# A change to a kernel

A Trainium2 kernel in Tile. Each change is traced through the code before it is run; then its result is given, and at the end why.

## The inputs

From the reference program:

~~~python
kernel_name = 'mk_xattn_ffn_d2_seqx_r4_e822e7'
~~~

The reference program's inputs, by name, type and shape:

~~~text
x: float32 [16, 512, 256]
ctx_1024: float32 [16, 64, 256]
mask_SxS2_bk0: bool [512, 64]
mask_BxS2_bk1: bool [16, 64]
L0_xattn_Wq: float32 [256, 256]
L0_xattn_bq: float32 [256]
L0_xattn_Wk: float32 [256, 256]
L0_xattn_bk: float32 [256]
L0_xattn_Wv: float32 [256, 256]
L0_xattn_bv: float32 [256]
L0_xattn_Wo: float32 [256, 256]
L0_xattn_bo: float32 [256]
L0_ffn_Wr: float32 [256, 8]
L0_ffn_br: float32 [8]
L0_ffn_W_up: float32 [4, 256, 682]
L0_ffn_b_up: float32 [4, 682]
L0_ffn_W_down: float32 [8, 682, 256]
L0_ffn_b_down: float32 [8, 256]
L1_xattn_wq: float32 [256, 256]
L1_xattn_bq: float32 [256]
L1_xattn_wk: float32 [256, 256]
L1_xattn_bk: float32 [256]
L1_xattn_wv: float32 [256, 256]
L1_xattn_bv: float32 [256]
L1_xattn_wo: float32 [256, 256]
L1_xattn_bo: float32 [256]
L1_ffn_Wg: float32 [8, 256, 256]
L1_ffn_Wu: float32 [8, 256, 256]
L1_ffn_Wd: float32 [8, 256, 256]
L1_ffn_Wr: float32 [256, 8]
L1_ffn_temperature: float32 [1]
~~~

## The kernel

This version passes the check below.

~~~python
import math
from contextlib import ExitStack
import numpy as np
import concourse.bass as bass
import concourse.tile as tile
from concourse import mybir
from concourse.masks import make_identity
from concourse._compat import with_exitstack
F32 = mybir.dt.float32
F32R = mybir.dt.float32r
F16 = mybir.dt.float16
BF16 = mybir.dt.bfloat16
I32 = mybir.dt.int32
U8 = mybir.dt.uint8
AF = mybir.ActivationFunctionType
ALU = mybir.AluOpType
AX = mybir.AxisListType
PSUM = bass.MemoryType.PSUM
DRAM = bass.MemoryType.DRAM
P = 128
B, S, D = 16, 512, 256
SK = 64
H, HD = 16, 16
NP = H // 2
VW = 2 * HD + 2
NT = B * S
NJ = S // P
NC = D // P
NE = 8
CAP = NT // NE
F0 = 682
FC = 114
FCH = [(i * FC, min(FC, F0 - i * FC)) for i in range((F0 + FC - 1) // FC)]
NF = len(FCH)
FLAST = FCH[-1][1]
ROW = D + NE
I1 = 256
EPS = 1e-5
NEG = -100000000.0
BIG = 1e30
KR = 96
KM = 4
ESH = 15 * math.log(2.0)
GOLDEN_CENTER = 1.0 / math.e
GOLDEN_LOWER = 0.5 - math.log(4.0 / 3.0)
GOLDEN_UPPER = 0.5
def bc(ap, axis, shape):
    return ap.unsqueeze(axis).to_broadcast(shape)
@with_exitstack
def xattn_moe_kernel(ctx: ExitStack, tc: tile.TileContext, a: dict, out: bass.AP):
    nc = tc.nc
    const = ctx.enter_context(tc.tile_pool(name="const", bufs=1))
    dram = ctx.enter_context(tc.tile_pool(name="dram", bufs=1, space=DRAM))
    x1_d = dram.tile([NT, D], F32, name="x1_d")
    h1_d = dram.tile([NT, ROW], F32, name="h1_d")
    w1_d = dram.tile([NE, P, 3 * 2 * NC * I1], F32, name="w1_d")
    k_d = [dram.tile([2, D, B * SK], F32, name=f"k_d{n}") for n in range(2)]
    nm_d = [dram.tile([B, 32, S], F32, name=f"nm_d{n}") for n in range(2)]
    ident = const.tile([P, P], F32, name="ident")
    make_identity(nc, ident)
    esh = const.tile([P, 1], F32, name="esh")
    nc.gpsimd.memset(esh, ESH)
    neg = const.tile([P, 1], F32, name="neg")
    nc.gpsimd.memset(neg, NEG)
    ones2 = const.tile([32, 2, SK], F32, name="ones2")
    nc.gpsimd.memset(ones2, 1.0)
    nc.gpsimd.affine_select(
        out=ones2, in_=ones2, pattern=[[-2, 2], [0, SK]], compare_op=ALU.is_ge,
        fill=0.0, base=0, channel_multiplier=1,
    )
    nc.gpsimd.affine_select(
        out=ones2, in_=ones2, pattern=[[2, 2], [0, SK]], compare_op=ALU.is_ge,
        fill=0.0, base=1, channel_multiplier=-1,
    )
    ksts, vbds = [], []
    for i in range(2):
        k = const.tile([P, NP, 2 * SK], F32R, name=f"kst{i}")
        nc.vector.memset(k.bitcast(F32), 0.0)
        nc.vector.tensor_copy(
            k[KR:P], bc(ones2.rearrange("r i k -> r (i k)"), 1, [32, NP, 2 * SK])
        )
        ksts.append(k)
        v = const.tile([P, NP, 3, VW], BF16, name=f"vbd{i}")
        nc.vector.memset(v, 0.0)
        nc.vector.memset(v[0:64, :, 0, HD : HD + 1], 1.0)
        nc.vector.memset(v[64:128, :, 0, VW - 1 : VW], 1.0)
        vbds.append(v)
    lay = {}
    def layer(n, pool):
        w = {}
        for k in "qo":
            for s in "hl":
                w[k + s] = pool.tile([P, NC, D], F32R, name=f"w{k}{s}{n}")
        w["v3"] = pool.tile([P, B // 2, 3, D], BF16, name=f"v3{n}")
        w["bq"] = pool.tile([P, NC], F32, name=f"bq{n}")
        w["bo"] = pool.tile([P, D], F32, name=f"bo{n}")
        lay[n] = w
    def products(ps, pairs):
        last = len(pairs) - 1
        for i, ((lh, ll), (rh, rl)) in enumerate(pairs):
            nc.tensor.matmul(ps, lhsT=lh, rhs=rl, start=(i == 0), stop=False)
            nc.tensor.matmul(ps, lhsT=ll, rhs=rh, start=False, stop=False)
            nc.tensor.matmul(ps, lhsT=lh, rhs=rh, start=False, stop=(i == last))
    def layernorm(wk, x, h, act):
        st = wk.tile([P, NJ, 6], F32, tag="ln_st", name="ln_st")
        mv = wk.tile([P, NJ, 2], F32, tag="ln_mv", name="ln_mv")
        ve = wk.tile([P, NJ], F32, tag="ln_ve", name="ln_ve")
        rs = wk.tile([P, NJ], F32, tag="ln_rs", name="ln_rs")
        t = wk.tile([P, NJ], F32, tag="ln_t", name="ln_t")
        for j in range(NJ):
            nc.vector.bn_stats(st[:, j, :], x[:, j, :])
        for j in range(NJ):
            nc.vector.bn_aggr(mv[:, j, :], st[:, j, :])
        v = nc.vector
        v.tensor_scalar(ve, mv[:, :, 1], EPS, None, ALU.add)
        v.tensor_scalar(
            rs.bitcast(I32), ve.bitcast(I32), -0.5, float(0x5F3759DF), ALU.mult, ALU.add
        )
        for _ in range(3):
            v.scalar_tensor_tensor(t, rs, -0.5, rs, ALU.mult, ALU.mult)
            v.tensor_tensor(t, t, ve, ALU.mult)
            v.scalar_tensor_tensor(rs, t, 1.5, rs, ALU.add, ALU.mult)
        if act:
            v.scalar_tensor_tensor(t, mv[:, :, 0], -1.0, rs, ALU.mult, ALU.mult)
            for j in range(NJ):
                nc.scalar.activation(
                    h[:, j, :], x[:, j, :], AF.Identity, bias=t[:, j : j + 1], scale=rs[:, j : j + 1]
                )
        else:
            for j in range(NJ):
                nc.vector.tensor_scalar(
                    h[:, j, :], x[:, j, :], mv[:, j, 0:1], rs[:, j : j + 1], ALU.subtract, ALU.mult
                )
    def split_ps(hi, lo, ps):
        nc.scalar.copy(hi, ps)
        nc.vector.tensor_tensor(lo, ps, hi, ALU.subtract)
    def attention(n, b, wk, bank, x, acc, opt):
        w = lay[n]
        kst, vbd = ksts[b % 2], vbds[b % 2]
        for i in range(2):
            for q, s in enumerate((0, 0, 1)):
                r = 32 * q + 16 * i
                nc.sync.dma_start(
                    out=kst[r : r + 16, :, bass.ts(i, SK)].bitcast(F32),
                    in_=k_d[n][s, :, bass.ts(b, SK)].rearrange("(q i d) k -> i d q k", i=2, d=HD)[i],
                )
        h = wk.tile([P, NJ, D], F32, tag="h", name="h")
        layernorm(wk, x, h, opt["act"])
        nc.gpsimd.tensor_tensor(acc, x, bc(w["bo"], 1, [P, NJ, D]), ALU.add)
        yield
        hT = [wk.tile([P, NC, S], F32R, tag=f"hT{s}", name=f"hT{s}") for s in "hl"]
        for c in range(NC):
            ps = bank("hT")
            for j in range(NJ):
                nc.tensor.transpose(ps[:, bass.ts(j, P)], h[:, j, bass.ts(c, P)], ident)
            split_ps(hT[0][:, c, :], hT[1][:, c, :], ps)
            yield
        q = [wk.tile([P, NC, S], F32R, tag=f"q{s}", name=f"q{s}") for s in "hl"]
        for m in range(NC):
            ps = bank("q")
            products(ps, [
                ((w["qh"][:, c, bass.ts(m, P)], w["ql"][:, c, bass.ts(m, P)]), (hT[0][:, c, :], hT[1][:, c, :]))
                for c in range(NC)
            ])
            bq = w["bq"][:, m : m + 1]
            nc.scalar.activation(q[0][:, m, :], ps, AF.Identity, bias=bq)
            nc.vector.scalar_tensor_tensor(q[1][:, m, :], ps, bq, q[0][:, m, :], ALU.add, ALU.subtract)
            yield
        T = wk.tile([P, NP, S], F32R, tag="T", name="T")
        Tv = T.rearrange("r (m k) t -> r m k t", k=4)
        for i, s in enumerate((0, 1, 0)):
            for k in range(4):
                nc.sync.dma_start(
                    out=Tv[bass.ts(i, 32), :, k, :].bitcast(F32), in_=q[s][bass.ts(k, 32)].bitcast(F32)
                )
        rows = bass.ts(b % 2, SK)
        vsrc = w["v3"][rows, b // 2].rearrange("k t (q i d) -> k i q t d", i=2, d=HD)
        nc.vector.tensor_copy(vbd[0:64, :, :, 0:HD], vsrc[:, 0])
        nc.vector.tensor_copy(vbd[64:128, :, :, HD + 1 : VW - 1], vsrc[:, 1])
        hidden, penT = None, None
        if n == 1:
            hidden, pen = opt["hidden"](wk, b)
            ps = bank("pen")
            for j in range(NJ):
                nc.tensor.transpose(ps[:, bass.ts(j, P)], pen[:, j].rearrange("p i k -> p (i k)"), ident)
            penT = wk.tile([P, S], F32, tag="penT", name="penT")
            nc.scalar.copy(penT, ps)
        yield
        yield
        mx = wk.tile([P, NJ, H], F32, tag="mx", name="mx")
        nm = wk.tile([P, NJ, 2, 2, NP], F32R, tag="nm", name="nm")
        for j in range(NJ):
            for g in range(2):
                sc = bank("sc")
                for k in range(4):
                    p = 4 * g + k
                    nc.tensor.matmul(
                        sc[:, bass.ts(k, P)], lhsT=T[:KR, p, bass.ts(j, P)], rhs=kst[:KR, p, :],
                        start=True, stop=True,
                    )
                scv = sc.rearrange("p (h k) -> p h k", k=SK)
                if n == 1:
                    nc.vector.copy_predicated(
                        scv, bc(hidden[:, j, :], 1, [P, 8, SK]), bc(neg, 2, [P, 8, SK])
                    )
                nc.vector.tensor_reduce(mx[:, j, bass.ts(g, 8)], scv, AX.X, ALU.max)
                yield
        for i in range(2):
            m = mx.rearrange("p j (q i) -> p i j q", i=2)[:, i]
            nc.vector.tensor_scalar(nm[:, :, i, 0, :], m, -1.0, None, ALU.mult)
        for i in range(2):
            m = mx.rearrange("p j (q i) -> p i j q", i=2)[:, i]
            nc.vector.scalar_tensor_tensor(nm[:, :, i, 1, :], m, -1.0, nm[:, :, i, 0, :], ALU.mult, ALU.subtract)
        ps = bank("nm")
        for j in range(NJ):
            nc.tensor.transpose(
                ps[:32, bass.ts(j, P)], nm[:, j].rearrange("p i s q -> p (i s q)").bitcast(F32), ident
            )
        nmT = wk.tile([32, S], F32, tag="nmT", name="nmT")
        nc.scalar.copy(nmT, ps[:32, :])
        nc.sync.dma_start(out=nm_d[n][b], in_=nmT)
        nc.sync.dma_start(
            out=T[KR : KR + KM].bitcast(F32), in_=nm_d[n][b].rearrange("(r q) t -> r q t", q=NP)
        )
        yield
        yield
        yield
        eh = wk.tile([P, NP, S], F16, tag="eh", name="eh")
        el = wk.tile([P, NP, S], F16, tag="el", name="el")
        for p in range(NP):
            ps = bank("sT")
            nc.tensor.matmul(ps, lhsT=kst[: KR + KM, p, :], rhs=T[: KR + KM, p, :], start=True, stop=True)
            e = wk.tile([P, S], F32, tag="e", name="e", bufs=3)
            if n == 1:
                nc.vector.scalar_tensor_tensor(e, ps, 0.0, penT, ALU.min, ALU.add)
                nc.scalar.activation(e, e, AF.Exp, bias=esh)
            else:
                nc.scalar.activation(e, ps, AF.Exp, bias=esh)
            opt["copy_e"](eh[:, p, :], e)
            nc.gpsimd.tensor_tensor(el[:, p, :], e, eh[:, p, :], ALU.subtract)
            yield
        yield
        for jj in range(NJ // 2):
            o = wk.tile([P, 2, D], F32, tag="o", name="o")
            for k in range(2):
                j = 2 * jj + k
                js = bass.ts(j, P)
                ov = o[:, k, :].rearrange("p (h d) -> p h d", d=HD)
                if opt["wide"]:
                    for g in range(2):
                        av = bank("av")[:, : 4 * 3 * VW].rearrange("p (q w) -> p q w", q=4)
                        for i in range(4):
                            p = 4 * g + i
                            vb = vbd[:, p].rearrange("k t w -> k (t w)")
                            nc.tensor.matmul(av[:, i], lhsT=eh[:, p, js], rhs=vb, start=True, stop=False)
                            nc.tensor.matmul(
                                av[:, i, : 2 * VW], lhsT=el[:, p, js], rhs=vb[:, : 2 * VW], start=False, stop=True
                            )
                        avv = av.rearrange("p q (t i d) -> p t q i d", t=3, i=2)
                        rc = wk.tile([P, 8], F32, tag="rc", name="rc")
                        og = ov[:, bass.ts(g, 8), :]
                        og4 = og.rearrange("p (q i) d -> p q i d", i=2)
                        nc.vector.reciprocal(rc.rearrange("p (q i) -> p q i", i=2), avv[:, 0, :, :, HD])
                        nc.vector.tensor_copy(og4, avv[:, 2, :, :, :HD])
                        nc.vector.tensor_tensor(og4, avv[:, 1, :, :, :HD], og4, ALU.add)
                        nc.vector.tensor_tensor(og4, avv[:, 0, :, :, :HD], og4, ALU.add)
                        nc.vector.tensor_tensor(og, og, bc(rc, 2, [P, 8, HD]), ALU.mult)
                        yield
                else:
                    av = bank("av")
                    for p in range(NP):
                        terms = [(eh, 2), (el, 1), (eh, 1), (el, 0), (eh, 0)]
                        for i, (t, v) in enumerate(terms):
                            nc.tensor.matmul(
                                av[:, bass.ts(p, VW)], lhsT=t[:, p, js], rhs=vbd[:, p, v, :],
                                start=(i == 0), stop=(i == len(terms) - 1),
                            )
                    avv = av[:, : H * (HD + 1)].rearrange("p (h d) -> p h d", d=HD + 1)
                    rc = wk.tile([P, H], F32, tag="rc", name="rc")
                    nc.vector.reciprocal(rc, avv[:, :, HD])
                    nc.vector.tensor_tensor(ov, avv[:, :, 0:HD], bc(rc, 2, [P, H, HD]), ALU.mult)
                    yield
            yield
            ps = bank("oT")
            for k in range(2):
                for c in range(NC):
                    nc.tensor.transpose(ps[:, bass.ts(2 * k + c, P)], o[:, k, bass.ts(c, P)], ident)
            oT = [wk.tile([P, 2 * NC, P], F32R, tag=f"oT{s}", name=f"oT{s}") for s in "hl"]
            split_ps(oT[0].rearrange("p a t -> p (a t)"), oT[1].rearrange("p a t -> p (a t)"), ps)
            yield
            ps = bank("o")
            for k in range(2):
                products(ps[:, bass.ts(k, D)], [
                    ((oT[0][:, 2 * k + c, :], oT[1][:, 2 * k + c, :]), (w["oh"][:, c, :], w["ol"][:, c, :]))
                    for c in range(NC)
                ])
            av2 = acc[:, 2 * jj : 2 * jj + 2, :].rearrange("p j d -> p (j d)")
            nc.vector.tensor_tensor(av2, ps, av2, ALU.add)
            yield
    def prepare(n, sp, bank):
        w = lay[n]
        nc.sync.dma_start(out=w["bo"], in_=a[f"bo{n}"].partition_broadcast(P))
        nc.sync.dma_start(out=w["bq"], in_=a[f"bq{n}"])
        nc.vector.tensor_scalar(w["bq"], w["bq"], 0.25, None, ALU.mult)
        bk = sp.tile([P, NC], F32, name=f"bk{n}")
        nc.sync.dma_start(out=bk, in_=a[f"bk{n}"])
        bv = sp.tile([P, D], F32, name=f"bv{n}")
        nc.sync.dma_start(out=bv, in_=a[f"bv{n}"].partition_broadcast(P))
        cx = sp.tile([P, NC, B * SK], F32, tag="big", name="cx")
        nc.sync.dma_start(out=cx, in_=a["ctxT"].rearrange("(c p) k -> p c k", p=P))
        cT = [sp.tile([P, NC, B * SK], F32R, tag=f"cT{s}", name=f"cT{s}") for s in "hl"]
        def load(k, hi, lo, scale=1.0):
            t = sp.tile([P, NC, D], F32, tag="wst", name="wst", bufs=2)
            nc.sync.dma_start(out=t, in_=a[f"W{k}{n}"].rearrange("(c p) m -> p c m", p=P))
            nc.scalar.activation(hi, t, AF.Copy, scale=scale)
            nc.vector.scalar_tensor_tensor(lo, t, scale, hi, ALU.mult, ALU.subtract)
        wk_ = [sp.tile([P, NC, D], F32R, tag=f"wk{s}", name=f"wk{s}") for s in "hl"]
        wv_ = [sp.tile([P, NC, D], F32R, tag=f"wv{s}", name=f"wv{s}") for s in "hl"]
        load("k", *wk_)
        for c in range(NC):
            nc.scalar.copy(cT[0][:, c, :], cx[:, c, :])
            nc.vector.tensor_tensor(cT[1][:, c, :], cx[:, c, :], cT[0][:, c, :], ALU.subtract)
        load("q", w["qh"], w["ql"], 0.25)
        yield
        for m in range(NC):
            for half in range(2):
                cols = bass.ts(half, 512)
                ps = bank("k")
                products(ps, [
                    ((wk_[0][:, c, bass.ts(m, P)], wk_[1][:, c, bass.ts(m, P)]), (cT[0][:, c, cols], cT[1][:, c, cols]))
                    for c in range(NC)
                ])
                kk = [sp.tile([P, 512], F32R, tag=f"kk{s}", name=f"kk{s}", bufs=2) for s in "hl"]
                b1 = bk[:, m : m + 1]
                nc.scalar.activation(kk[0], ps, AF.Identity, bias=b1)
                nc.vector.scalar_tensor_tensor(kk[1], ps, b1, kk[0], ALU.add, ALU.subtract)
                for s in range(2):
                    nc.sync.dma_start(out=k_d[n][s, bass.ts(m, P), cols], in_=kk[s].bitcast(F32))
                yield
        load("v", *wv_)
        load("o", w["oh"], w["ol"])
        yield
        for t in range(B // 2):
            ps = bank("v")
            products(ps[:, :D], [
                ((cT[0][:, c, bass.ts(t, P)], cT[1][:, c, bass.ts(t, P)]), (wv_[0][:, c, :], wv_[1][:, c, :]))
                for c in range(NC)
            ])
            v = sp.tile([P, D], F32, tag="vv", name="vv", bufs=2)
            nc.vector.tensor_tensor(v, ps[:, :D], bv, ALU.add)
            nc.vector.tensor_copy(w["v3"][:, t, 0, :], v)
            nc.gpsimd.tensor_tensor(v, v, w["v3"][:, t, 0, :], ALU.subtract)
            nc.vector.tensor_copy(w["v3"][:, t, 1, :], v)
            nc.gpsimd.tensor_tensor(w["v3"][:, t, 2, :], v, w["v3"][:, t, 1, :], ALU.subtract)
            yield
    def copy_dve(o, i):
        nc.vector.tensor_copy(o, i)
    def copy_act(o, i):
        nc.scalar.copy(o, i)
    hp = ctx.enter_context(tc.tile_pool(name="hp", bufs=1))
    gates = hp.tile([P, NJ, NE, B], F32, name="gates")
    with tc.tile_pool(name="wa1", bufs=1) as w1, tc.tile_pool(name="pa", bufs=8, space=PSUM) as pa:
        stack = ctx.enter_context(ExitStack())
        def bank(name):
            return pa.tile([P, 512], F32, tag="bank", name=name)
        layer(0, w1)
        with tc.tile_pool(name="setup0", bufs=1) as sp:
            for _ in prepare(0, sp, bank):
                pass
        wk = stack.enter_context(tc.tile_pool(name="wa", bufs=2))
        wr0 = w1.tile([P, NC, NE], F32, name="wr0")
        nc.sync.dma_start(out=wr0, in_=a["Wr0"].rearrange("(c p) e -> p c e", p=P))
        br0 = w1.tile([P, NE], F32, name="br0")
        nc.sync.dma_start(out=br0, in_=a["br0"].partition_broadcast(P))
        sh = [P, NJ, NE]
        opt0 = {"act": True, "copy_e": copy_act, "wide": False}
        def block(b):
            x = wk.tile([P, NJ, D], F32, tag="x", name="x")
            nc.sync.dma_start(out=x, in_=a["x"][b].rearrange("(p j) d -> p j d", j=NJ))
            acc = wk.tile([P, NJ, D], F32, tag="acc", name="acc", bufs=4)
            yield from attention(0, b, wk, bank, x, acc, opt0)
            nc.sync.dma_start(out=x1_d[bass.ts(b, S), :].rearrange("(p j) d -> p j d", j=NJ), in_=acc)
            h1 = wk.tile([P, NJ, ROW], F32, tag="h1", name="h1")
            layernorm(wk, acc, h1[:, :, 0:D], True)
            yield
            hT = wk.tile([P, NC, S], F32, tag="h1T", name="h1T", bufs=1)
            for c in range(NC):
                ps = bank("h1T")
                for j in range(NJ):
                    nc.tensor.transpose(ps[:, bass.ts(j, P)], h1[:, j, bass.ts(c, P)], ident)
                nc.scalar.copy(hT[:, c, :], ps)
                yield
            ps = bank("r")
            for j in range(NJ):
                for c in range(NC):
                    nc.tensor.matmul(
                        ps[:, bass.ts(j, NE)], lhsT=hT[:, c, bass.ts(j, P)], rhs=wr0[:, c, :],
                        start=(c == 0), stop=(c == NC - 1),
                    )
            z = wk.tile(sh, F32, tag="z", name="z")
            nc.vector.tensor_tensor(
                z, ps[:, : NJ * NE].rearrange("p (j e) -> p j e", e=NE), bc(br0, 1, sh), ALU.add
            )
            zs = wk.tile([P, NJ], F32, tag="zs", name="zs")
            nc.vector.tensor_reduce(zs, z, AX.X, ALU.max)
            nc.gpsimd.tensor_tensor(z, z, bc(zs, 2, sh), ALU.subtract)
            nc.scalar.activation(z, z, AF.Exp)
            yield
            zr = wk.tile([P, NJ], F32, tag="zr", name="zr")
            nc.vector.tensor_reduce(zr, z, AX.X, ALU.add)
            nc.vector.reciprocal(zr, zr)
            nc.gpsimd.tensor_tensor(h1[:, :, D:ROW], z, bc(zr, 2, sh), ALU.mult)
            nc.gpsimd.tensor_tensor(gates[:, :, :, b], z, bc(zr, 2, sh), ALU.mult)
            nc.sync.dma_start(out=h1_d[bass.ts(b, S), :].rearrange("(p j) d -> p j d", j=NJ), in_=h1)
            yield
        def pipeline(gens, lag):
            active, tick = [], 0
            gens = list(gens)
            while gens or active:
                if gens and tick % lag == 0:
                    active.append(gens.pop(0))
                for g in list(active):
                    if next(g, "end") == "end":
                        active.remove(g)
                tick += 1
        pipeline([block(b) for b in range(B)], 15)
        stack.close()
    layer(1, ctx.enter_context(tc.tile_pool(name="lay1", bufs=1)))
    with tc.tile_pool(name="wb1", bufs=1) as w1, tc.tile_pool(name="wbw", bufs=2) as wp, \
            tc.tile_pool(name="pb", bufs=8, space=PSUM) as pb:
        def bank(name):
            return pb.tile([P, 512], F32, tag="bank", name=name)
        stackb = ctx.enter_context(ExitStack())
        grp = w1.tile([P, 8, 16], F32, name="grp")
        nc.gpsimd.memset(grp, 1.0)
        nc.gpsimd.affine_select(
            out=grp, in_=grp, pattern=[[-16, 8], [0, 16]], compare_op=ALU.is_ge,
            fill=0.0, base=0, channel_multiplier=1,
        )
        nc.gpsimd.affine_select(
            out=grp, in_=grp, pattern=[[16, 8], [0, 16]], compare_op=ALU.is_ge,
            fill=0.0, base=15, channel_multiplier=-1,
        )
        bup = w1.tile([P, NE // 2, NF], F32, name="bup")
        nc.sync.dma_start(out=bup, in_=a["b_up"])
        def split_w(hi, lo, t):
            nc.scalar.copy(hi, t)
            nc.gpsimd.tensor_tensor(lo, t, hi, ALU.subtract)
        def load_up(g):
            w = [wp.tile([P, NC, F0], F32R, tag=f"wup{s}", name=f"wup{s}") for s in "hl"]
            for c in range(NC):
                t = wp.tile([P, F0], F32, tag="wst", name="wst")
                nc.sync.dma_start(out=t, in_=a["W_up"][g, bass.ts(c, P), :])
                split_w(w[0][:, c, :], w[1][:, c, :], t)
            return w
        def load_down(e):
            w = [wp.tile([P, NF, D], F32R, tag=f"wdn{s}", name=f"wdn{s}") for s in "hl"]
            full = (NF - 1) * FC
            t = wp.tile([P, NF, D], F32, tag="wst2", name="wst2", bufs=1)
            nc.sync.dma_start(
                out=t[:FC, : NF - 1, :], in_=a["W_down"][e, :full, :].rearrange("(c p) d -> p c d", p=FC)
            )
            nc.sync.dma_start(out=t[:FLAST, NF - 1, :], in_=a["W_down"][e, full:, :])
            nc.sync.dma_start(out=t[FLAST : FLAST + 1, NF - 1, :], in_=a["b_down"][e : e + 1, :])
            split_w(w[0][:FC, : NF - 1], w[1][:FC, : NF - 1], t[:FC, : NF - 1])
            r = FLAST + 1
            split_w(w[0][:r, NF - 1], w[1][:r, NF - 1], t[:r, NF - 1])
            return w
        wups = {0: load_up(0)}
        wdns = {0: load_down(0)}
        posf = w1.tile([P, NJ, NE, B], F32, name="posf")
        with tc.tile_pool(name="tk", bufs=1) as tk, tc.tile_pool(name="setup1", bufs=1) as sp:
            low = tk.tile([P, P], F32, name="low")
            nc.gpsimd.affine_select(
                out=low, in_=grp.rearrange("p h s -> p (h s)"), pattern=[[1, P]],
                compare_op=ALU.is_gt, fill=0.0, base=0, channel_multiplier=-1,
            )
            same = grp.rearrange("p h s -> p (h s)")
            v = tk.tile([P, P, NJ], F32, name="v")
            ps = bank("ps_g")
            for j in range(NJ):
                nc.tensor.transpose(ps[:, bass.ts(j, P)], gates[:, j].rearrange("p e b -> p (e b)"), ident)
            nc.vector.tensor_copy(v.rearrange("r p j -> r j p"), ps.rearrange("r (j p) -> r j p", j=NJ))
            v = v.rearrange("r p j -> r (p j)")
            def over_rows(m, x, name):
                t = bank(name)
                nc.tensor.matmul(t[:, 0:1], lhsT=m, rhs=x, start=True, stop=True)
                return t[:, 0:1]
            kv = prepare(1, sp, bank)
            thr = tk.tile([P, 1], I32, name="thr")
            nc.vector.memset(thr, 0)
            with tc.tile_pool(name="tk2", bufs=2) as t2:
                for bit in range(29, -1, -1):
                    cand = t2.tile([P, 1], I32, tag="cand", name="cand")
                    nc.vector.tensor_scalar(cand, thr, 1 << bit, None, ALU.bitwise_or)
                    ge = t2.tile([P, S], F32, tag="ge", name="ge")
                    cnt = t2.tile([P, 1], F32, tag="cnt", name="cnt")
                    nc.vector.tensor_scalar(
                        ge, v, cand.bitcast(F32), None, ALU.is_ge, ALU.add, accum_out=cnt
                    )
                    tot = over_rows(same, cnt, "ps_n")
                    keep = t2.tile([P, 1], I32, tag="keep", name="keep")
                    nc.vector.tensor_scalar(keep, tot, float(CAP), None, ALU.is_ge)
                    nc.vector.copy_predicated(thr, keep, cand)
                    if bit % 2 == 0:
                        next(kv, None)
            for _ in kv:
                pass
            thf = thr.bitcast(F32)
            gt = tk.tile([P, S], F32, name="gt")
            ngt = tk.tile([P, 1], F32, name="ngt")
            nc.vector.tensor_scalar(gt, v, thf, None, ALU.is_gt, ALU.add, accum_out=ngt)
            eq = tk.tile([P, S], F32, name="eq")
            nc.vector.tensor_scalar(eq, v, thf, None, ALU.is_equal)
            zero = tk.tile([P, S], F32, name="zero")
            nc.gpsimd.memset(zero, 0.0)
            run = tk.tile([P, S], F32, name="run")
            nc.vector.tensor_tensor_scan(run, eq, zero, 0.0, ALU.add, ALU.add)
            room = tk.tile([P, 1], F32, name="room")
            nc.vector.tensor_scalar(room, over_rows(same, ngt, "ps_gt"), -1.0, float(CAP), ALU.mult, ALU.add)
            nc.vector.tensor_tensor(room, room, over_rows(low, run[:, S - 1 : S], "ps_eq"), ALU.subtract)
            sel = tk.tile([P, S], F32, name="sel")
            nc.vector.scalar_tensor_tensor(sel, run, room, eq, ALU.is_le, ALU.mult)
            nc.vector.tensor_tensor(sel, sel, gt, ALU.add)
            run2 = tk.tile([P, S], F32, name="run2")
            nc.vector.tensor_tensor_scan(run2, sel, zero, 0.0, ALU.add, ALU.add)
            off = tk.tile([P, 1], F32, name="off")
            nc.vector.tensor_copy(off, over_rows(low, run2[:, S - 1 : S], "ps_off"))
            slot = tk.tile([P, P, NJ], F32, name="slot")
            nc.vector.scalar_tensor_tensor(
                slot.rearrange("r p j -> r (p j)"), run2, off, sel, ALU.add, ALU.mult
            )
            ps = bank("ps_s")
            for j in range(NJ):
                nc.tensor.transpose(ps[:, bass.ts(j, P)], slot[:, :, j], ident)
            nc.vector.tensor_copy(posf.rearrange("p j e b -> p (j e b)"), ps)
        flat = "p j e b -> p (j e b)"
        posi = w1.tile([P, NJ, NE, B], I32, name="posi")
        lo = w1.tile([P, NJ, NE, B], F16, name="lo")
        hi = w1.tile([P, NJ, NE, B], F16, name="hi")
        part = w1.tile([P, NJ * NE * B], I32, name="part")
        nc.vector.tensor_scalar(posi, posf, 1.0, None, ALU.subtract)
        nc.vector.tensor_scalar(part, posi.rearrange(flat), 127, None, ALU.bitwise_and)
        nc.vector.tensor_copy(lo.rearrange(flat), part)
        nc.vector.tensor_scalar(part, posi.rearrange(flat), 7, None, ALU.arith_shift_right)
        nc.vector.tensor_copy(hi.rearrange(flat), part)
        iota = w1.tile([P, P], F16, name="iota")
        nc.gpsimd.iota(iota, [[1, P]], base=0, channel_multiplier=0, allow_small_or_imprecise_dtypes=True)
        rowi = w1.tile([P, NJ], I32, name="rowi")
        nc.gpsimd.iota(rowi, [[1, NJ]], base=0, channel_multiplier=NJ)
        rowp = w1.tile([P, 2, NJ], I32, name="rowp")
        nc.vector.tensor_scalar(rowp[:, 0], rowi, 7, None, ALU.arith_shift_right)
        nc.vector.tensor_scalar(rowp[:, 1], rowi, 127, None, ALU.bitwise_and)
        tokf = w1.tile([P, 2, NJ], F32, name="tokf")
        nc.vector.tensor_copy(tokf, rowp)
        blk = w1.tile([P, B], F32, name="blk")
        nc.gpsimd.iota(blk, [[4, B]], base=0, channel_multiplier=0, allow_small_or_imprecise_dtypes=True)
        tokhi = w1.tile([P, NJ, B], F16, name="tokhi")
        nc.vector.tensor_tensor(
            tokhi, bc(tokf[:, 0], 2, [P, NJ, B]), bc(blk, 1, [P, NJ, B]), ALU.add
        )
        toklo = w1.tile([P, NJ], F16, name="toklo")
        nc.vector.tensor_copy(toklo, tokf[:, 1])
        NS = CAP // P
        wk = stackb.enter_context(tc.tile_pool(name="wb", bufs=2))
        wm = stackb.enter_context(tc.tile_pool(name="wbm", bufs=1))
        def select(e):
            ohi = wk.tile([P, NJ, B, 2, NS], F16, tag="ohi", name="ohi")
            for j in range(NJ):
                nc.vector.tensor_tensor(
                    ohi[:, j, :, 0], bc(hi[:, j, e, :], 2, [P, B, NS]), bc(iota[:, :NS], 1, [P, B, NS]), ALU.is_equal
                )
            for j in range(NJ):
                nc.gpsimd.tensor_tensor(
                    ohi[:, j, :, 1], ohi[:, j, :, 0], bc(toklo[:, j : j + 1], 2, [P, B, NS]), ALU.mult
                )
            for j in range(NJ):
                nc.gpsimd.tensor_tensor(
                    ohi[:, j, :, 0], ohi[:, j, :, 0], bc(tokhi[:, j], 2, [P, B, NS]), ALU.mult
                )
            pid = bank("ps_id")
            nb = 8
            for j in range(NJ):
                for b0 in range(0, B, nb):
                    olo = wk.tile([P, nb, P], F16, tag="olo", name="olo")
                    nc.vector.tensor_tensor(
                        olo, bc(lo[:, j, e, b0 : b0 + nb], 2, [P, nb, P]), bc(iota, 1, [P, nb, P]), ALU.is_equal
                    )
                    for b in range(b0, b0 + nb):
                        nc.tensor.matmul(
                            pid[:, : 2 * NS], lhsT=olo[:, b - b0, :], rhs=ohi[:, j, b].rearrange("p s n -> p (s n)"),
                            start=(j == 0 and b == 0), stop=(j == NJ - 1 and b == B - 1),
                        )
            part = wk.tile([P, NS], F32, tag="part", name="part")
            nc.vector.tensor_copy(part, pid[:, NS : 2 * NS])
            idx = wk.tile([P, NS], I32, tag="idx", name="idx", bufs=3)
            nc.vector.scalar_tensor_tensor(idx, pid[:, :NS], 128.0, part, ALU.mult, ALU.add)
            toks = []
            for t in range(NS):
                tok = wk.tile([P, ROW], F32, tag="tok", name="tok", bufs=12)
                nc.gpsimd.indirect_dma_start(
                    out=tok, out_offset=None, in_=h1_d[:, :],
                    in_offset=bass.IndirectOffsetOnAxis(ap=idx[:, t : t + 1], axis=0),
                )
                toks.append(tok)
            return idx, toks
        mids = []
        for i in range(2):
            mh = wm.tile([P, NF, 512], F32R, name=f"midh{i}")
            ml = wm.tile([P, NF, 512], F32R, name=f"midl{i}")
            nc.vector.memset(mh[96:128, NF - 1, :].bitcast(F32), 1.0)
            nc.vector.memset(ml[96:128, NF - 1, :].bitcast(F32), 0.0)
            mids.append((mh, ml))
        def split_expert(e):
            for i, k in enumerate(("Wg", "Wu", "Wd")):
                t = wp.tile([P, NC * I1], F32, tag="w1t", name="w1t")
                nc.sync.dma_start(
                    out=t.rearrange("p (c i) -> p c i", c=NC), in_=a[k][e].rearrange("(c p) i -> p c i", p=P)
                )
                w = wp.tile([P, 2, NC * I1], F32R, tag="w1s", name="w1s")
                s = 0.5 if k == "Wd" else 1.0
                nc.scalar.activation(w[:, 0], t, AF.Copy, scale=s)
                nc.vector.scalar_tensor_tensor(w[:, 1], t, s, w[:, 0], ALU.mult, ALU.subtract)
                nc.sync.dma_start(
                    out=w1_d[e, :, i * 2 * NC * I1 : (i + 1) * 2 * NC * I1],
                    in_=w.rearrange("p s k -> p (s k)").bitcast(F32),
                )
                yield
        def background():
            for e in range(NE):
                yield from split_expert(e)
        bg = background()
        chosen = {0: select(0)}
        for e in range(NE):
            if e + 1 < NE:
                chosen[e + 1] = select(e + 1)
                wdns[e + 1] = load_down(e + 1)
                if e % 2 == 1:
                    wups[(e + 1) // 2] = load_up((e + 1) // 2)
            g = e // 2
            idx, toks = chosen.pop(e)
            wup, wdn = wups[g], wdns.pop(e)
            for half in range(CAP // 512):
                tT = [wk.tile([P, NC, 512], F32R, tag=f"tT{s}", name=f"tT{s}") for s in "hl"]
                for c in range(NC):
                    ps = bank("ps_tT")
                    for i in range(4):
                        nc.tensor.transpose(ps[:, bass.ts(i, P)], toks[4 * half + i][:, bass.ts(c, P)], ident)
                    split_ps(tT[0][:, c, :], tT[1][:, c, :], ps)
                mh, ml = mids[half]
                for f, (f0, fs) in enumerate(FCH):
                    ps = bank("ps_up")
                    products(ps[:fs, :], [
                        ((wup[0][:, c, f0 : f0 + fs], wup[1][:, c, f0 : f0 + fs]), (tT[0][:, c, :], tT[1][:, c, :]))
                        for c in range(NC)
                    ])
                    m = wk.tile([P, 512], F32, tag="m", name="m", bufs=3)
                    nc.scalar.activation(m[:fs], ps[:fs, :], AF.Silu, bias=bup[:fs, g, f : f + 1])
                    nc.scalar.copy(mh[:fs, f, :], m[:fs])
                    nc.vector.tensor_tensor(ml[:fs, f, :], m[:fs], mh[:fs, f, :], ALU.subtract)
                next(bg, None)
                for i in range(4):
                    t = 4 * half + i
                    ps = bank("ps_dn")
                    ks = [fs + 1 if f == NF - 1 else fs for f, (f0, fs) in enumerate(FCH)]
                    products(ps[:, :D], [
                        ((mh[:k, f, bass.ts(i, P)], ml[:k, f, bass.ts(i, P)]), (wdn[0][:k, f, :], wdn[1][:k, f, :]))
                        for f, k in enumerate(ks)
                    ])
                    y = wk.tile([P, D], F32, tag="y", name="y", bufs=4)
                    nc.vector.tensor_scalar(y, ps[:, :D], toks[t][:, D + e : D + e + 1], None, ALU.mult)
                    nc.gpsimd.indirect_dma_start(
                        out=x1_d[:, :],
                        out_offset=bass.IndirectOffsetOnAxis(ap=idx[:, t : t + 1], axis=0),
                        in_=y, in_offset=None, compute_op=ALU.add,
                    )
                next(bg, None)
        for _ in bg:
            pass
        stackb.close()
    with tc.tile_pool(name="wc", bufs=1) as wk, tc.tile_pool(name="wc1", bufs=1) as w1, \
            tc.tile_pool(name="pc", bufs=3, space=PSUM) as pc:
        def bank(name):
            return pc.tile([P, 512], F32, tag="bank", name=name)
        wr16 = w1.tile([P, NC, 2 * NE], F32R, name="wr16")
        wrt = w1.tile([P, NC, NE], F32, name="wrt")
        nc.sync.dma_start(out=wrt, in_=a["Wr1"].rearrange("(c p) e -> p c e", p=P))
        nc.vector.tensor_copy(wr16[:, :, 0:NE], wrt)
        nc.vector.tensor_tensor(wr16[:, :, NE:], wrt, wr16[:, :, 0:NE], ALU.subtract)
        rtemp = w1.tile([P, 1], F32, name="rtemp")
        nc.sync.dma_start(out=rtemp, in_=a["temperature"].partition_broadcast(P))
        nc.vector.reciprocal(rtemp, rtemp)
        nc.vector.tensor_scalar(rtemp, rtemp, -1.0, None, ALU.mult)
        hq8 = w1.tile([P, NJ, SK], U8, name="hq8")
        nc.sync.dma_start(out=hq8, in_=a["mask_q"].rearrange("(p j) k -> p j k", j=NJ))
        hq = w1.tile([P, NJ, SK], F32, name="hq")
        nc.vector.tensor_scalar(hq, hq8, -1.0, 1.0, ALU.mult, ALU.add)
        hb8 = w1.tile([P, B, SK], U8, name="hb8")
        nc.sync.dma_start(
            out=hb8.rearrange("p b k -> p (b k)"),
            in_=a["mask_b"].rearrange("b k -> (b k)").partition_broadcast(P),
        )
        hb = w1.tile([P, B, SK], BF16, name="hb")
        nc.vector.tensor_scalar(hb, hb8, -1.0, 1.0, ALU.mult, ALU.add)
        def hidden(wk, b):
            hi = wk.tile([P, NJ, SK], I32, tag="hid", name="hid")
            hf = wk.tile([P, NJ, SK], F32, tag="hidf", name="hidf")
            sh = [P, NJ, SK]
            nc.vector.tensor_tensor(hf, hq, bc(hb[:, b, :], 1, sh), ALU.max)
            nc.vector.tensor_copy(hi, hf)
            al = wk.tile([P, NJ], F32, tag="hida", name="hida")
            nc.vector.tensor_reduce(al, hf, AX.X, ALU.min)
            nc.vector.tensor_scalar(al, al, BIG, -BIG, ALU.mult, ALU.add)
            pen = wk.tile([P, NJ, 2, SK], F32, tag="pen", name="pen")
            for i in range(2):
                nc.gpsimd.tensor_tensor(pen[:, :, i, :], hf, bc(al, 2, sh), ALU.mult)
            return hi, pen
        before = w1.tile([P, NE, NE], F32, name="before")
        nc.gpsimd.memset(before, 1.0)
        nc.gpsimd.affine_select(
            out=before, in_=before, pattern=[[1, NE], [-1, NE]], compare_op=ALU.is_gt,
            fill=0.0, base=0, channel_multiplier=0,
        )
        sh = [P, NJ, NE]
        sh4 = [P, NJ, NE, NE]
        def routing(z):
            def small(name, shape=sh):
                return wk.tile(shape, F32, tag=name, name=name)
            inh = small("r_inh")
            nc.vector.tensor_scalar(inh, z, rtemp, 80.0, ALU.mult, ALU.min)
            nc.scalar.activation(inh, inh, AF.Exp)
            nc.vector.tensor_scalar(inh, inh, 1.0, None, ALU.add)
            nc.vector.reciprocal(inh, inh)
            zone = small("r_zone")
            nc.vector.tensor_scalar(zone, inh, GOLDEN_UPPER, None, ALU.is_le)
            nc.vector.scalar_tensor_tensor(zone, inh, GOLDEN_LOWER, zone, ALU.is_ge, ALU.mult)
            dist = small("r_dist")
            nc.vector.tensor_scalar(dist, inh, GOLDEN_CENTER, None, ALU.subtract)
            nc.vector.scalar_tensor_tensor(dist, dist, -1.0, dist, ALU.mult, ALU.max)
            wt = wk.tile(sh, F32, tag="r_w", name="r_w", bufs=2)
            nc.scalar.activation(wt, dist, AF.Exp, scale=-1.0 / 0.1)
            fb = small("r_fb")
            nc.scalar.activation(fb, dist, AF.Exp, scale=-1.0 / 0.3)
            nc.gpsimd.tensor_tensor(wt, wt, zone, ALU.mult)
            yield
            c1, c2 = small("r_c1", sh4), small("r_c2", sh4)
            other, own = bc(fb, 2, sh4), bc(fb, 3, sh4)
            nc.vector.tensor_tensor(c1, other, own, ALU.is_gt)
            nc.vector.tensor_tensor(c2, other, own, ALU.is_equal)
            nc.gpsimd.tensor_tensor(c2, c2, bc(before, 1, sh4), ALU.mult)
            nc.gpsimd.tensor_tensor(c1, c1, c2, ALU.add)
            yield
            rank = small("r_rank")
            nc.vector.tensor_reduce(rank, c1, AX.X, ALU.add)
            nc.vector.scalar_tensor_tensor(fb, rank, 1.5, fb, ALU.is_lt, ALU.mult)
            sums = small("r_sum", [P, NJ])
            def normalise(t):
                nc.vector.tensor_reduce(sums, t, AX.X, ALU.add)
                nc.vector.tensor_scalar(sums, sums, 1e-8, None, ALU.max)
                nc.vector.reciprocal(sums, sums)
                nc.vector.tensor_tensor(t, t, bc(sums, 2, sh), ALU.mult)
            normalise(fb)
            yield
            none = small("r_none", [P, NJ])
            nc.vector.tensor_reduce(none, wt, AX.X, ALU.add)
            nc.vector.tensor_scalar(none, none, 1e-8, None, ALU.is_lt)
            nc.vector.tensor_tensor(fb, fb, bc(none, 2, sh), ALU.mult)
            nc.vector.tensor_tensor(wt, wt, fb, ALU.add)
            normalise(wt)
            yield
            return wt
        opt1 = {"act": False, "copy_e": copy_act, "wide": True, "hidden": hidden}
        def attended(b, res):
            x = wk.tile([P, NJ, D], F32, tag="x", name="x2")
            nc.sync.dma_start(out=x, in_=x1_d[bass.ts(b, S), :].rearrange("(p j) d -> p j d", j=NJ))
            acc = wk.tile([P, NJ, D], F32, tag="acc", name="acc", bufs=2)
            yield from attention(1, b, wk, bank, x, acc, opt1)
            h3 = wk.tile([P, NJ, D], F32, tag="h", name="h3")
            layernorm(wk, acc, h3, False)
            yield
            hT = [wk.tile([P, NC, S], F32R, tag=f"h3T{s}", name=f"h3T{s}", bufs=2) for s in "hl"]
            for c in range(NC):
                ps = bank("h3T")
                for j in range(NJ):
                    nc.tensor.transpose(ps[:, bass.ts(j, P)], h3[:, j, bass.ts(c, P)], ident)
                split_ps(hT[0][:, c, :], hT[1][:, c, :], ps)
                yield
            ps = bank("zT")
            for c in range(NC):
                nc.tensor.matmul(ps[: 2 * NE, :], lhsT=wr16[:, c, :], rhs=hT[0][:, c, :], start=(c == 0), stop=False)
                nc.tensor.matmul(
                    ps[:NE, :], lhsT=wr16[:, c, :NE], rhs=hT[1][:, c, :], start=False, stop=(c == NC - 1)
                )
            zT = wk.tile([2 * NE, S], F32, tag="zT", name="zT")
            nc.scalar.copy(zT, ps[: 2 * NE, :])
            yield
            ps = bank("z")
            for j in range(NJ):
                nc.tensor.transpose(ps[:, bass.ts(j, 2 * NE)], zT[:, bass.ts(j, P)], ident[: 2 * NE, : 2 * NE])
            zv = ps[:, : NJ * 2 * NE].rearrange("p (j s e) -> p s j e", s=2, e=NE)
            z = wk.tile(sh, F32, tag="z", name="z")
            nc.vector.tensor_copy(z, zv[:, 1])
            nc.vector.tensor_tensor(z, zv[:, 0], z, ALU.add)
            yield
            wt = yield from routing(z)
            res[b] = (acc, hT, wt)
        def weights(e):
            w = wk.tile([P, 3, 2, NC, I1], F32R, tag="wexp", name="wexp", bufs=2)
            nc.sync.dma_start(
                out=w.rearrange("p m s c i -> p (m s c i)").bitcast(F32), in_=w1_d[e]
            )
            return w
        res = {}
        for _ in attended(0, res):
            pass
        NSTEP = 60
        w = weights(0)
        for b in range(B):
            acc, hT, wt = res.pop(b)
            nxt = attended(b + 1, res) if b + 1 < B else iter(())
            state = [0.0]
            def advance(k):
                state[0] += k
                while state[0] >= 1:
                    state[0] -= 1
                    next(nxt, None)
            pend = None
            def down(pend):
                hh, w, e = pend
                for jj in range(NJ // 2):
                    ps = pc.tile([P, 512], F32, tag="dn", name="dn", bufs=2)
                    for k in range(2):
                        js = bass.ts(2 * jj + k, P)
                        products(ps[:, bass.ts(k, D)], [
                            ((hh[i][0][:, js], hh[i][1][:, js]), (w[:, 2, 0, i, :], w[:, 2, 1, i, :]))
                            for i in range(NC)
                        ])
                    for k in range(2):
                        j = 2 * jj + k
                        nc.vector.scalar_tensor_tensor(
                            acc[:, j, :], ps[:, bass.ts(k, D)], wt[:, j, e : e + 1], acc[:, j, :],
                            ALU.mult, ALU.add,
                        )
                    advance(NSTEP / 32)
            for e in range(NE):
                hh = []
                for i in range(NC):
                    gu = []
                    for m in range(2):
                        ps = pc.tile([P, 512], F32, tag="gu", name="gu", bufs=3)
                        products(ps, [
                            ((w[:, m, 0, c, bass.ts(i, P)], w[:, m, 1, c, bass.ts(i, P)]), (hT[0][:, c, :], hT[1][:, c, :]))
                            for c in range(NC)
                        ])
                        gu.append(ps)
                    th = wk.tile([P, S], F32, tag="th", name="th", bufs=2)
                    nc.scalar.activation(th, gu[0], AF.Tanh, scale=0.5)
                    nc.vector.scalar_tensor_tensor(th, th, 1.0, gu[0], ALU.add, ALU.mult)
                    nc.vector.tensor_tensor(th, th, gu[1], ALU.mult)
                    hs = [wk.tile([P, S], F32R, tag=f"hh{s}", name=f"hh{s}", bufs=4) for s in "hl"]
                    nc.scalar.copy(hs[0], th)
                    nc.gpsimd.tensor_tensor(hs[1], th, hs[0], ALU.subtract)
                    hh.append(hs)
                    advance(NSTEP / 32)
                if pend is not None:
                    down(pend)
                pend = (hh, w, e)
                if e + 1 < NE or b + 1 < B:
                    w = weights((e + 1) % NE)
            down(pend)
            for _ in nxt:
                pass
            nc.sync.dma_start(out=out[b].rearrange("(p j) d -> p j d", j=NJ), in_=acc)
def _columns(v):
    return np.ascontiguousarray(np.asarray(v).reshape(NC, P).T)
def kernel(**inputs):
    import concourse.bacc as bacc
    from concourse.bass_utils import run_bass_kernel_spmd
    i = {k: np.asarray(v) for k, v in inputs.items()}
    host = {
        "x": i["x"],
        "ctxT": i["ctx_1024"].reshape(B * SK, D).T,
        "mask_q": i["mask_SxS2_bk0"],
        "mask_b": i["mask_BxS2_bk1"],
    }
    for n in range(2):
        for k in "qkvo":
            host[f"W{k}{n}"] = i[f"L0_xattn_W{k}"] if n == 0 else i[f"L1_xattn_w{k}"].T
            bias = i[f"L{n}_xattn_b{k}"]
            host[f"b{k}{n}"] = _columns(bias) if k in "qk" else bias
    host["Wr0"], host["br0"] = i["L0_ffn_Wr"], i["L0_ffn_br"]
    host["W_up"], host["W_down"], host["b_down"] = i["L0_ffn_W_up"], i["L0_ffn_W_down"], i["L0_ffn_b_down"]
    bup = np.zeros((NE // 2, P, NF), np.float32)
    for f, (f0, fs) in enumerate(FCH):
        bup[:, :fs, f] = i["L0_ffn_b_up"][:, f0 : f0 + fs]
    host["b_up"] = bup.transpose(1, 0, 2)
    host["Wg"], host["Wu"], host["Wd"] = i["L1_ffn_Wg"], i["L1_ffn_Wu"], i["L1_ffn_Wd"]
    host["Wr1"], host["temperature"] = i["L1_ffn_Wr"], i["L1_ffn_temperature"]
    nc = bacc.Bacc("TRN2", target_bir_lowering=False, num_devices=1)
    arrays, aps = {}, {}
    for name, v in host.items():
        v = np.ascontiguousarray(v)
        arrays[f"in_{name}"] = v
        aps[name] = nc.dram_tensor(f"in_{name}", v.shape, mybir.dt.from_np(v.dtype), kind="ExternalInput").ap()
    out = nc.dram_tensor("out_0", (B, S, D), F32, kind="ExternalOutput").ap()
    with tile.TileContext(nc) as tc:
        xattn_moe_kernel(tc, aps, out)
    r = run_bass_kernel_spmd(nc, [arrays], core_ids=[0])
    return r.results[0]["out_0"]
~~~

## The check

Each version is built for the chip and then run in the instruction-level simulator with its race detector on. The run must end, and the outputs must be finite and agree with the reference within bounds. A version can fail by a data race, a semaphore race, a deadlock, NaN or inf, wrong values, a read of memory that it has not written, or a refusal by the build. The simulator fills memory that was never written with NaN and refuses most reads of bytes that still belong to an earlier tile. Tile gives a tile its slot at its first write; tiles of one tag take their slots in the order in which the code first writes them, while other ready work may be reordered; a deadlock over slots is found when the kernel is built.

## Change 1, to the kernel above

~~~diff
--- before.py
+++ after.py
@@ -423,7 +423,7 @@
                     if next(g, "end") == "end":
                         active.remove(g)
                 tick += 1
-        pipeline([block(b) for b in range(B)], 15)
+        pipeline([block(b) for b in range(B)], 12)
         stack.close()
     layer(1, ctx.enter_context(tc.tile_pool(name="lay1", bufs=1)))
     with tc.tile_pool(name="wb1", bufs=1) as w1, tc.tile_pool(name="wbw", bufs=2) as wp, \
~~~

### Trace

1. The diff has one hunk. `pipeline([block(b) for b in range(B)], 15)` becomes `..., 12)`. It changes the trace order of the 16 layer 0 blocks: block b starts at tick 12b. Touched by the new interleaving are the const tiles `ksts[b % 2]` and `vbds[b % 2]`, the `wa` tags (bufs=2, `acc` 4, `e` 3, `h1T` 1) and the PSUM tag `bank` (8). No shape or size changes.

2. Segments of one block, numbered by `next` calls from 0:
   - 0: x load, kst DMAs, layernorm, acc.
   - 1-2: hT. 3-4: q.
   - 5: T and the vbd copies. 6: empty.
   - 7-14: the eight (j,g) score maxima.
   - 15: nm, nmT, the T row load. 16-17: empty.
   - 18-25: `sT` for p=0..7. 26: empty.
   - 27, 28: av for j=0,1. 29: empty. 30: oT. 31: o.
   - 32, 33: av for j=2,3. 34: empty. 35: oT. 36: o.
   - 37: x1_d store, h1. 38-39: h1T. 40: router. 41: gates and h1_d store.

3. Could rotating slots form a cycle? Block b+2 starts at tick 24 after block b.
   - `T`: b's last read is tick 25; b+2 first writes it at 24+5=29.
   - `eh`, `el`: b's last read is 33; b+2 writes at 42.
   - `q`: last read 5, next needed 27. `nm`: 15 against 39.
   - `h`: last read 2, next 24.
   - `o`: b uses 27-30 and 32-35; b+1 begins at 39.
   - `oT`: 30-31 and 35-36; b+1 begins at 42.
   - `acc`: last read 37; b+4 starts at 48.
   - `h1`: 37-41; b+1 at 49. `h1T`, one slot: 38-40; b+1 at 50.
   - `z`: 40-41; b+1 at 52.
   - Every PSUM bank is consumed inside its own segment.
   No tile is asked for before its predecessor's last access is traced, so no slot cycle arises.

4. Are the non-rotating tiles safe? `kst, vbd = ksts[b % 2], vbds[b % 2]` gives blocks b and b+2 the same memory. Only trace order says whose data a read receives. At lag 15, b+2 writes kst at tick 30, after b's last read at 25, and vbd at 35, after b's last read at 33. Both held.

5. kst at lag 12, with b=0 and b+2=2. In tick 24 the `active` list runs block 0 first: segment 24, p=6. Block 2 then runs segment 0, whose DMAs `out=kst[r : r + 16, :, bass.ts(i, SK)]` replace all eight q entries in rows 0..95. In tick 25 block 0 traces p=7: `lhsT=kst[: KR + KM, p, :]`. That read now follows block 2's write and receives block 2's keys. Block 7 against 9 repeats this at ticks 108 and 109; block 13 against 15 at 180 and 181. Blocks 14 and 15 have no successor.

6. vbd at lag 12: block 2 executes segment 5 at tick 29, writing `vbd[0:64, :, :, 0:HD]` and the lower half. Block 0 reads vbd in segments 32 and 33 afterwards. Its j=2 and j=3 tokens therefore use block 2's values, in all heads. Blocks 0..13 are all affected.

7. Is this a race? The accesses are ordered by the traced dependencies; the order itself is the wrong one. It is neither unordered nor a read of unwritten bytes.

8. Do the results stay finite? For p=7 the T rows KR.. carry the negative maxima of block b's own scores, taken in segments 7-14 with the right keys. The exponent then uses the keys of b+2. `bias=esh` multiplies by 2^15, and `copy_e(eh...)` stores F16, whose largest finite value is 65504. A foreign score exceeding the old maximum by about 0.69 overflows to inf. Then `el = e - eh` is -inf, and the av products combine inf with -inf or with the zeros of vbd: NaN. In the passing order the exponent is at most about zero and the value near 32768.

9. The input scales are not printed. With score deviation near 1, maxima over 64 keys of two sequences differ by more than 0.69 in many of the 14*512*2 affected rows. With deviation near 0.1 they would not, and steps 5 and 6 would leave finite wrong values.

10. Forecast: failure is certain on every schedule, since two shared tiles are overwritten in trace order. The F16 overflow in heads 14 and 15 would precede any output comparison, so non-finite values rank first, with finite wrong values the close alternative. No deadlock, race or build refusal is supported.

Verdict before the run: it produces NaN or inf (chance of passing: 2 in 100).

### Result

The version produced NaN or inf.

~~~text
NonfiniteError: eh_558 has 925 nonfinite elements, 1.41143798828125%
~~~

## Trying a fix

Steps 5 and 8 found it: 925 of `eh_558`'s elements, 1.411% of 65536, the size of one `[P, S]` slice, are nonfinite. The repair must write `kst` and `vbd` after block b's last reads; later segments need no memory, unlike third buffers.

~~~diff
--- before.py
+++ after.py
@@ -138,11 +138,4 @@
         w = lay[n]
         kst, vbd = ksts[b % 2], vbds[b % 2]
-        for i in range(2):
-            for q, s in enumerate((0, 0, 1)):
-                r = 32 * q + 16 * i
-                nc.sync.dma_start(
-                    out=kst[r : r + 16, :, bass.ts(i, SK)].bitcast(F32),
-                    in_=k_d[n][s, :, bass.ts(b, SK)].rearrange("(q i d) k -> i d q k", i=2, d=HD)[i],
-                )
         h = wk.tile([P, NJ, D], F32, tag="h", name="h")
         layernorm(wk, x, h, opt["act"])
@@ -174,8 +167,11 @@
                     out=Tv[bass.ts(i, 32), :, k, :].bitcast(F32), in_=q[s][bass.ts(k, 32)].bitcast(F32)
                 )
-        rows = bass.ts(b % 2, SK)
-        vsrc = w["v3"][rows, b // 2].rearrange("k t (q i d) -> k i q t d", i=2, d=HD)
-        nc.vector.tensor_copy(vbd[0:64, :, :, 0:HD], vsrc[:, 0])
-        nc.vector.tensor_copy(vbd[64:128, :, :, HD + 1 : VW - 1], vsrc[:, 1])
+        for i in range(2):
+            for g, s in enumerate((0, 0, 1)):
+                r = 32 * g + 16 * i
+                nc.sync.dma_start(
+                    out=kst[r : r + 16, :, bass.ts(i, SK)].bitcast(F32),
+                    in_=k_d[n][s, :, bass.ts(b, SK)].rearrange("(q i d) k -> i d q k", i=2, d=HD)[i],
+                )
         hidden, penT = None, None
         if n == 1:
@@ -223,4 +219,8 @@
             out=T[KR : KR + KM].bitcast(F32), in_=nm_d[n][b].rearrange("(r q) t -> r q t", q=NP)
         )
+        rows = bass.ts(b % 2, SK)
+        vsrc = w["v3"][rows, b // 2].rearrange("k t (q i d) -> k i q t d", i=2, d=HD)
+        nc.vector.tensor_copy(vbd[0:64, :, :, 0:HD], vsrc[:, 0])
+        nc.vector.tensor_copy(vbd[64:128, :, :, HD + 1 : VW - 1], vsrc[:, 1])
         yield
         yield
~~~

At lag 12 block b+2 now writes `kst` in segment 5, tick 29 after block b's start, past the last read at 25, and `vbd` in segment 15, tick 39, past 33. Their own first reads are segments 7 and 27. No space or yield is added, so layer 1 keeps its count. The remaining risk is a slot conflict of lag 12 that the NaN hid; the lifetimes in step 3 speak against it. Chance of passing: 93 in 100.

The patched version passed the check.

The run confirms the patch in the simulator; the patched version was not run on a chip. It cures the fault: `kst` and `vbd` are written after block b's last reads, and lag 12 stays. The two moves were not tested apart. Given up is lead: the `kst` DMAs come two segments before their first read instead of seven, and the `vbd` copies twelve instead of 22, in layer 1 too. Third buffers were another place to mend.

## Why change 1 failed

The rule that decides the case comes from the code: `ksts` and `vbds` each hold two fixed tiles, picked by `b % 2`, and a read gets whatever was last written in trace order. Before the change, only the lag of 15 kept block b+2's writes behind block b's last reads. A chip would be harmed too: the ordered instructions use the wrong keys and values.

The trace in hindsight. The forecast was right, and by the real cause. Step 5 decided it, with step 8 turning wrong keys into F16 overflow; both hold on a recount. Step 9 rested on input scales that are not printed; the result settles that the scores differ enough to overflow. The second fault, `vbd` overwritten at tick 29 before reads at 32 and 33 (step 6), is real in the code but is not what the message reports. The patched version does not have it, since block 2 fills `vbd` in segment 15, at tick 39. The forecast of the fix named a slot conflict that the NaN hid; a deadlock over slots could not have been hidden so, because it is found when the kernel is built, and change 1 was built and run. That agrees with step 3.

To carry over. When the interleaving of generators is changed, compare for every fixed buffer that they share, such as one chosen by `b % 2`, the tick of its next write with the tick of its last read, counting the order within a tick; pool rotation does not protect such tiles.
